# A change to a kernel

A Trainium2 kernel in Tile for eight cores. Each change is traced through the code before it is run; then its result is given, and at the end why.

## The inputs

From the reference program:

~~~python
kernel_name = 'mk_adaln_d1_jaxref_r4_eddf33'
~~~

The reference program's inputs, by name, type and shape, before any split over the cores:

~~~text
L0_attn_x: bfloat16 [16, 1024, 256]
L0_attn_q_w: bfloat16 [256, 256]
L0_attn_q_b: bfloat16 [256]
L0_attn_k_w: bfloat16 [256, 256]
L0_attn_k_b: bfloat16 [256]
L0_attn_v_w: bfloat16 [256, 256]
L0_attn_v_b: bfloat16 [256]
L0_attn_o_w: bfloat16 [256, 256]
L0_attn_o_b: bfloat16 [256]
L0_ffn_w_gate: bfloat16 [704, 256]
L0_ffn_w_up: bfloat16 [704, 256]
L0_ffn_w_down: bfloat16 [256, 704]
L0_c: bfloat16 [16, 256]
L0_wmod: bfloat16 [256, 1536]
~~~

## The kernel

This version passes the check below. Parts that the changes do not touch are left out, as marked.

~~~python
import numpy as np
import concourse.bass as bass
import concourse.tile as tile
from concourse import mybir
from contextlib import ExitStack
F32 = mybir.dt.float32
BF = mybir.dt.bfloat16
F16 = mybir.dt.float16
I32 = mybir.dt.int32
I16 = mybir.dt.int16
ACT = mybir.ActivationFunctionType
OP = mybir.AluOpType
X = mybir.AxisListType.X
D, H, HD, S, I = 256, 16, 16, 1024, 704
CR = 63
# ... lines 16 to 24 left out
def _consts(nc):
# ... lines 26 to 28 left out
    hi = ali.astype(np.float16)
    lo = (ali - hi.astype(np.float32)).astype(np.float16)
    kaug = np.zeros((2, 2, 16, 8, 512), np.float16)
    qaug = np.zeros((2, 16, 8, 512), np.float16)
    for h in range(H):
        for c in range(2):
            kaug[c, h % 2, 0, h // 2] = hi[h, 512 * c:512 * c + 512]
            kaug[c, h % 2, 1, h // 2] = lo[h, 512 * c:512 * c + 512]
# ... lines 37 to 41 left out
    B = -60000.0
    msk = np.stack([np.where(f > p, B, 0.0), np.where(f > p + 64, B, 0.0),
                    np.where(p > f, B, 0.0), np.where(p + 64 > f, B, 0.0)], 1)
    msk = np.concatenate([msk, msk], 0).astype(np.float16)
    i64 = np.concatenate([np.eye(64), np.eye(64)], 0).astype(np.float16)
    c = {}
    c["kaug"] = nc.inline_tensor(kaug, name="c_kaug")
    c["qaug"] = nc.inline_tensor(qaug, name="c_qaug")
    c["msk"] = nc.inline_tensor(msk, name="c_msk")
    c["i64"] = nc.inline_tensor(i64, name="c_i64")
    c["id32"] = nc.inline_tensor(np.eye(128, dtype=np.float32), name="c_id32")
    c["id16"] = nc.inline_tensor(np.eye(128, dtype=np.float16), name="c_id16")
    c["nid16"] = nc.inline_tensor((-np.eye(128)).astype(np.float16), name="c_nid16")
    return c
def kernel(tc, ins, outs):
    nc = tc.nc
    V, G, A, PE, SP = nc.vector, nc.gpsimd, nc.scalar, nc.tensor, nc.sync
    consts = _consts(nc)
    x_in, c_in = ins["L0_attn_x"], ins["L0_c"]
    out = outs[0]
    with ExitStack() as es:
# ... lines 63 to 72 stand in the diff
        cs = cp.tile([2, D], BF, name="cs")
        SP.dma_start(cs[:], c_in[:, :])
        xs = []
        for b in range(2):
            xt = cp.tile([128, 8, D], BF, name=f"xt{b}")
            xs.append(xt)
        def load_x(b, q):
            SP.dma_start(xs[b][:, 4 * q:4 * q + 4, :], x_in[b, 512 * q:512 * q + 512, :].rearrange("(t p) f -> p t f", p=128))
        load_x(0, 0)
        wm = cp.tile([128, 2, 6 * D], BF, name="wm")
        A.dma_start(wm[:], ins["L0_wmod"].rearrange("(k p) f -> p k f", p=128))
        id32 = cp.tile([128, 128], F32, name="id32")
        id16 = cp.tile([128, 128], F16, name="id16")
        nid16 = cp.tile([128, 128], F16, name="nid16")
        msk = cp.tile([128, 4, 128], F16, name="msk")
        i64 = cp.tile([128, 64], F16, name="i64")
        A.dma_start(id32[:], consts["id32"][:, :])
# ... lines 90 to 96 stand in the diff
        for i, nm in enumerate(("q", "k", "v")):
            SP.dma_start(bcol[:, i, :], ins[f"L0_attn_{nm}_b"].rearrange("(k p) -> p k", p=128))
        SP.dma_start(nid16[:], consts["nid16"][:, :])
        SP.dma_start(msk[:], consts["msk"][:, :, :])
        SP.dma_start(i64[:], consts["i64"][:, :])
        idb = cp.tile([128, 128], BF, name="idb")
        V.tensor_copy(idb[:], id16[:])
        zero = cp.tile([128, 136], F16, name="zero")
        V.memset(zero[:], 0.0)
        QA, KA, VA = {}, {}, {}
        def alloc_attn(b, c):
            qa = bp.tile([128, 8, 512], F16, name="QA", bufs=2)
            ka = bp.tile([128, 8, 512], F16, name="KA", bufs=3)
            va = bp.tile([128, 4, H, HD + 1], F16, name="VA", bufs=4)
            for j in range(2):
                SP.dma_start(qa[64 * j + 48:64 * j + 64, :, :], consts["qaug"][j, :, :, :])
                SP.dma_start(ka[64 * j + 48:64 * j + 64, :, :], consts["kaug"][c, j, :, :, :])
            G.memset(va[:, :, :, HD:HD + 1], 1.0)
            QA[b, c], KA[b, c], VA[b, c] = qa, ka, va
        ct = cp.tile([2, D], F32, name="ct")
        A.activation(ct[:], cs[:], ACT.Tanh, scale=0.5)
        V.scalar_tensor_tensor(ct[:], ct[:], 1.0, cs[:], op0=OP.add, op1=OP.mult)
        c2 = ct
        V.tensor_scalar(c2[:], ct[:], 128.0, None, op0=OP.mult)
        sT = cp.tile([128, 2, 2], F32, name="sT")
        p0 = ps([128, 2, 2])
        for k in range(2):
            PE.transpose(p0[:, k, :], c2[:, 128 * k:128 * k + 128], id32[0:2, 0:2])
        V.tensor_copy(sT[:], p0[:])
        sH = cp.tile([128, 2, 2], F16, name="sH")
        sL = cp.tile([128, 2, 2], F16, name="sL")
        V.tensor_copy(sH[:], sT[:])
        V.tensor_sub(sL[:], sT[:], sH[:])
        modT = cp.tile([128, 4, 2], F32, name="modT")
        for m in range(4):
            p0 = ps([128, 2])
            n = 0
            for k in range(2):
                for s_ in (sH, sL):
                    PE.matmul(p0[:], lhsT=wm[:, k, 128 * m:128 * m + 128], rhs=s_[:, k, :], start=n == 0, stop=n == 3)
                    n += 1
            V.tensor_scalar(modT[:, m, :], p0[:], 1.0 / 256, 1.0 if m >= 2 else 0.0, op0=OP.mult, op1=OP.add)
        ones = cp.tile([128, 128], F16, name="ones")
        V.memset(ones[:], 1.0)
        wT = {}
        def load_wT(nm):
            t = cp.tile([128, 2, D], BF, name=f"w{nm}T")
            p0 = ps([128, 2, D], BF)
            for k in range(2):
                for m in range(2):
                    PE.transpose(p0[:, k, 128 * m:128 * m + 128], wns[nm][:, m, 128 * k:128 * k + 128], idb[:])
            if nm == "q":
                A.activation(t[:], p0[:], ACT.Copy, scale=0.25)
            else:
                A.activation(t[:], p0[:], ACT.Copy)
# ... lines 152 to 154 left out
        bc32 = cp.tile([128, 3, 2], F32, name="bc32")
        V.tensor_copy(bc32[:], bcol[:])
        V.tensor_scalar(bc32[:, 0, :], bcol[:, 0, :], 0.25, None, op0=OP.mult)
        def ln_acc(mv, tiles, a, e):
            for i in range(a, e):
                st6 = wp.tile([128, 6], F32, name="st6", bufs=4)
                V.bn_stats(st6[:], tiles[i])
                V.bn_aggr(mv[:, i, :], st6[:])
        def ln_fin(mv, nt):
# ... lines 164 to 166 left out
            nb = wp.tile([128, 4], F32, name="lnb")
            V.tensor_scalar(v[:, :nt], mv[:, :nt, 1], 1e-5, None, op0=OP.add)
            V.tensor_scalar(y[:, :nt].bitcast(I32), v[:, :nt].bitcast(I32), 1, None, op0=OP.logical_shift_right)
            V.tensor_scalar(y[:, :nt].bitcast(I32), y[:, :nt].bitcast(I32), -1.0, float(0x5F3759DF), op0=OP.mult, op1=OP.add)
            for _ in range(3):
                V.tensor_tensor(a[:, :nt], y[:, :nt], y[:, :nt], op=OP.mult)
                V.scalar_tensor_tensor(a[:, :nt], a[:, :nt], -0.5, v[:, :nt], op0=OP.mult, op1=OP.mult)
                V.scalar_tensor_tensor(y[:, :nt], a[:, :nt], 1.5, y[:, :nt], op0=OP.add, op1=OP.mult)
            V.scalar_tensor_tensor(nb[:, :nt], mv[:, :nt, 0], -1.0, y[:, :nt], op0=OP.mult, op1=OP.mult)
            return y, nb
        qk_ready = set()
        used = [0, 0]
        def acq(k=0):
            while used[k] >= 2:
                yield
            used[k] += 1
        def rel(k=0):
            used[k] -= 1
        def qkv(b, hf):
            sc = nc.dram_tensor(f"sc{b}{hf}", [2, 2, 256, 512], F16)
            tl = [xs[b][:, 4 * hf + t, :] for t in range(4)]
            mv = wp.tile([128, 4, 2], F32, name="mv", bufs=4)
            ln_acc(mv, tl, 0, 2)
            yield
            ln_acc(mv, tl, 2, 4)
# ... lines 192 to 213 stand in the diff
            for nm, dst, i in (("k", KA[b, hf], 1), ("q", QA[b, hf], 0)):
                for m in range(2):
                    hi = wp.tile([128, 512], F16, name="hi", bufs=3)
                    lo = wp.tile([128, 512], F16, name="lo", bufs=3)
                    yield from acq()
                    p0 = ps([128, 512])
                    nn = 0
                    for s_ in (hH, hL):
                        for k in range(2):
                            PE.matmul(p0[:], lhsT=wT[nm][:, k, 128 * m:128 * m + 128], rhs=s_[:, k, :], start=nn == 0, stop=nn == 3)
                            nn += 1
# ... lines 225 to 238 stand in the diff
                p0 = ps([128, 2, D])
                for t in range(2):
                    for k in range(2):
                        o = 128 * (2 * t2 + t)
                        PE.matmul(p0[:, t, :], lhsT=hH[:, k, o:o + 128], rhs=wT["v"][:, k, :], start=k == 0, stop=k == 1)
                yield
                A.activation(VA[b, hf][:, 2 * t2:2 * t2 + 2, :, 0:HD], p0[:].rearrange("p t (h d) -> p t h d", d=HD), ACT.Copy)
                rel()
                yield
            qk_ready.add((b, hf))
        def max_ops(b, c, g):
            qa = QA[b, c]
            W = c + 1
            mx = wp.tile([128, 2, 4, W], F32, name=f"mx{c}", bufs=4)
            out_ = []
# ... lines 254 to 272 stand in the diff
                    V.tensor_copy(m16[:], mx[:].rearrange("p j t w -> p (j t w)"))
                else:
# ... lines 275 to 287 stand in the diff
            mx = wp.tile([128, 2, 2, 4, W], F32, name=f"mx{c}")
            for g2 in range(2):
                g = 2 * gg + g2
                for t in range(4):
                    for cc in range(W):
                        nk = 512 if cc < c else 128 * (t + 1)
                        for j in range(2):
                            o = 64 * j
                            p0 = xp.tile([128, 512], F32, name="xps")
                            last = cc == c
                            PE.matmul(p0[:, :nk], lhsT=qa[o:o + CR, g, 128 * t:128 * t + 128], rhs=KA[b, cc][o:o + CR, g, 0:nk],
                                      start=True, stop=not last, tile_position=(o, 0), skip_group_check=True)
                            if last:
                                for u in range(2):
                                    PE.matmul(p0[:, nk - 128 + 64 * u:nk - 64 + 64 * u], lhsT=msk[o:o + 64, 2 + u, :], rhs=i64[o:o + 64, :],
                                              start=False, stop=u == 1, tile_position=(o, 0), skip_group_check=True)
                            V.tensor_reduce(mx[:, j, g2, t, cc:cc + 1], p0[:, :nk], axis=X, op=OP.max)
            m16 = wp.tile([128, 16], F16, name="m16")
            if c == 0:
                V.tensor_copy(m16[:], mx[:].rearrange("p j g t w -> p (j g t w)"))
            else:
                V.tensor_tensor(m16[:].rearrange("p (j g t) -> p j g t", j=2, g=2), mx[:, :, :, :, 0], mx[:, :, :, :, 1], op=OP.max)
            pT = ps([16, 128])
            PE.matmul(pT[:], lhsT=m16[:], rhs=nid16[:], start=True, stop=True)
            mT = wp.tile([16, 128], F16, name="mT")
            V.tensor_copy(mT[:], pT[:])
            for j in range(2):
                SP.dma_start(qa[64 * j + CR:64 * j + CR + 1, 2 * gg:2 * gg + 2, :], mT[8 * j:8 * j + 8, :])
        Os, Ps, Abs = {}, {}, {}
        def qk_exp(b, c, g, kt):
            qa = QA[b, c]
            q0 = max(0, 128 * kt - 512 * c)
            n = 512 - q0
            ka = KA[b, kt // 4]
            kc = 128 * (kt % 4)
            sts = [stp.tile([128, 512], F32, name="sps") for j in range(2)]
            for j in range(2):
                o = 64 * j
                PE.matmul(sts[j][:, :n], lhsT=ka[o:o + 64, g, kc:kc + 128], rhs=qa[o:o + 64, g, q0:512],
                          start=True, stop=kt < 4 * c, tile_position=(o, 0), skip_group_check=True)
            if kt >= 4 * c:
                for u in range(2):
                    for j in range(2):
                        o = 64 * j
                        PE.matmul(sts[j][:, 64 * u:64 * u + 64], lhsT=msk[o:o + 64, u, :], rhs=i64[o:o + 64, :], start=False,
                                  stop=u == 1, tile_position=(o, 0), skip_group_check=True)
            pj = []
            for j in range(2):
                P = pp.tile([128, 512], BF, name="P")
                A.activation(P[:, :n], sts[j][:, :n], ACT.Exp)
                pj.append(P)
            Ps[b, c, g, kt] = pj
        def pv(b, c, g, kt):
            q0 = max(0, 128 * kt - 512 * c)
            if kt == 0:
                O = op.tile([128, 4, 2, HD + 1], F32, name="O")
                Os[b, c, g] = O
                PE.matmul(O[:].rearrange("p a b c -> p (a b c)"), lhsT=zero[:, 0:128], rhs=zero[:, 0:136], start=True, stop=False, skip_group_check=True)
            O = Os[b, c, g]
            pj = Ps.pop((b, c, g, kt))
            for j in range(2):
                for qt in range(q0 // 128, 4):
                    off = 128 * qt - q0
                    PE.matmul(O[:, qt, j, :], lhsT=pj[j][:, off:off + 128], rhs=VA[b, kt // 4][:, kt % 4, 2 * g + j, :],
                              start=False, stop=kt == 4 * c + qt, skip_group_check=True)
            if kt == 4 * c + 3:
                Ab = Abs[b, c]
                R = wp.tile([128, 4, 2], F32, name="R")
                V.reciprocal(R[:], O[:, :, :, HD])
                V.tensor_tensor(Ab[:, :, 32 * g:32 * g + 32].rearrange("p t (j d) -> p t j d", j=2), O[:, :, :, 0:HD],
# ... lines 358 to 396 stand in the diff
            yield
        NW = 2 * 88 * 2 + 6 * 32
        wall = cp.tile([128, 8, NW], F16, name="wall")
        def ffn_weights():
            wmine = cp.tile([128, NW], F16, name="wmine")
            G.memset(wmine[:], 0.0)
            for i, nm in enumerate(("gate", "up")):
                wn = wp.tile([88, D], BF, name="fwn")
                SP.dma_start(wn[:], ins[f"L0_ffn_w_{nm}"][:, :])
                wq = wp.tile([88, D], F16, name="fwq")
                yield from quant32(wn[:].rearrange("p (a e) -> p a e", e=16), wq[:].rearrange("p (a e) -> p a e", e=16), 88, 16)
                yield from acq()
                p0 = ps([128, 2, 88], F16)
                for k in range(2):
                    PE.transpose(p0[:, k, :], wq[:, 128 * k:128 * k + 128], id16[:88, :88])
                yield
                V.tensor_copy(wmine[:, 176 * i:176 * i + 176], p0[:].rearrange("p k n -> p (k n)"))
                rel()
                yield
# ... lines 416 to 422 stand in the diff
                P = 128 if k < 5 else 64
                PE.transpose(p0[:P, k, :], wq[:, 128 * k:128 * k + P], id16[:32, :32])
            yield
            V.tensor_copy(wmine[:, 352:352 + 160], p0[:, 0:5, :].rearrange("p k n -> p (k n)"))
            V.tensor_copy(wmine[:64, 512:544], p0[:64, 5, :])
            rel()
            yield
            stack = ExitStack()
            cc = stack.enter_context(tc.collective(replica_groups=[list(range(8))], shared_outs=[wall[:]], sems=1))
            (recv,) = cc.sems
            yield
            cc.remote_dma_broadcast_einops(wall[:], wmine[:], remote_sem=recv, repeat="R p f -> S p R f")
            for _ in range(12):
                yield
            cc.wait_inc(recv, 16, acquire=[wall[:]])
            stack.close()
            wall_ok[0] = True
            yield
        wall_ok = [False]
        def w_gu(i, k, q):
            return wall[:, 2 * q:2 * q + 2, 176 * i + 88 * k:176 * i + 88 * k + 88]
        rowmod, woG, boG = {}, [], []
        def rowmods():
            sHB = cp.tile([128, 2, 2, 128], F16, name="sHB")
            sLB = cp.tile([128, 2, 2, 128], F16, name="sLB")
            sH32 = cp.tile([128, 2, 2], F32, name="sH32")
            sL32 = cp.tile([128, 2, 2], F32, name="sL32")
            G.tensor_copy(sH32[:], sH[:])
            G.tensor_copy(sL32[:], sL[:])
            for k in range(2):
                for b in range(2):
                    G.tensor_scalar(sHB[:, k, b, :], ones[:], sH32[:, k, b:b + 1], None, op0=OP.mult)
                    G.tensor_scalar(sLB[:, k, b, :], ones[:], sL32[:, k, b:b + 1], None, op0=OP.mult)
            for b in range(2):
                for sec, nm in ((2, "ga"), (3, "sb"), (4, "cb"), (5, "gb")):
                    yield from acq()
                    p0 = ps([128, D])
                    n = 0
                    for k in range(2):
                        for s_ in (sHB, sLB):
                            PE.matmul(p0[:], lhsT=s_[:, k, b, :], rhs=wm[:, k, D * sec:D * sec + D], start=n == 0, stop=n == 3)
                            n += 1
                    yield
                    t = cp.tile([128, D], F32, name=f"{nm}{b}")
                    if nm == "sb":
                        A.activation(t[:], p0[:], ACT.Copy, scale=1.0 / 256)
# ... lines 469 to 476 stand in the diff
                        V.tensor_scalar(mg[:], mg[:], 0.25, None, op0=OP.max)
                        V.scalar_tensor_tensor(t[:], sg[:], -1.0, mg[:], op0=OP.add, op1=OP.mult)
                    rowmod[nm, b] = t
                    rel()
                    yield
            yield from acq()
            load_wT("o")
            rel()
            obr = cp.tile([1, D], BF, name="obr")
            SP.dma_start(obr[:], ins["L0_attn_o_b"][:].unsqueeze(0))
            one1 = cp.tile([1, 128], BF, name="one1")
            V.memset(one1[:], 1.0)
            bvB = cp.tile([128, 2, 128], BF, name="bvB")
            for k in range(2):
                G.tensor_scalar(bvB[:, k, :], ones[:], bc32[:, 2, k:k + 1], None, op0=OP.mult)
            yield from acq()
            pbo = ps([128, D])
            PE.matmul(pbo[:], lhsT=one1[:], rhs=obr[:], start=True, stop=False)
# ... lines 495 to 510 stand in the diff
                woG.append((hi, lo))
                yield
        def bcn(t, n):
            return t[:].unsqueeze(1).broadcast_to([128, n, D])
        def ffn(b, c, t0, n, pa=None, bk=0):
# ... lines 516 to 548 stand in the diff
            G.tensor_tensor(h2[:, :n], h2[:, :n], bcn(rowmod["sb", b], n), op=OP.add)
# ... lines 550 to 556 stand in the diff
            for t in range(n):
# ... lines 558 to 564 stand in the diff
            ym = bp.tile([128, 2, D], BF, name="ym", bufs=4)
            yms[b, c, t0] = ym
            hhs = {}
            def gu(t):
                hh = wp.tile([128, I], F16, name="hh", bufs=4)
                hhs[t] = hh
                for q in range(4):
                    yield from acq(bk)
                    pg = pa([128, 2, 176])
                    for i in range(2):
                        for k in range(2):
                            PE.matmul(pg[:, i, :].rearrange("p (r n) -> p r n", r=2), lhsT=xT[:, t, k, :], rhs=w_gu(i, k, q), start=k == 0, stop=k == 1)
                    yield
                    th = wp.tile([128, 176], F32, name="th")
                    A.activation(th[:], pg[:, 0, :], ACT.Tanh, scale=0.5)
                    V.scalar_tensor_tensor(th[:], th[:], 1.0, pg[:, 0, :], op0=OP.add, op1=OP.mult)
                    V.tensor_tensor(hh[:, 176 * q:176 * q + 176], th[:], pg[:, 1, :], op=OP.mult)
# ... lines 582 to 588 stand in the diff
                for k in range(6):
                    P = 128 if k < 5 else 64
                    PE.transpose(pT2[:P, k, :], hq[:, 128 * k:128 * k + P], id16[:])
# ... lines 592 to 598 stand in the diff
                p0 = pa([128, D])
                for k in range(6):
# ... lines 601 to 609 stand in the diff
                yield from rest(0)
            else:
                a, e = gu(1), rest(0)
                while a or e:
                    if a and next(a, 1):
                        a = None
                    if e and next(e, 1):
                        e = None
                    yield
                yield from rest(1)
            ready.append((b, c, t0, n))
        yms, ready = {}, []
        def gathers():
            while True:
                if not ready:
                    yield
                    continue
                b, c, t0, ns = ready.pop(0)
                ym = yms[b, c, t0]
                every = nc.dram_tensor(f"ev{b}{c}{t0}", [8, 128, ns * D], BF)
                stack = ExitStack()
                cc = stack.enter_context(tc.collective(replica_groups=[list(range(8))], shared_outs=[every[:, :, :]], sems=1))
                (recv,) = cc.sems
                yield
                cc.remote_dma_broadcast_einops(every[:, :, :], ym[:, :ns, :].rearrange("p t f -> p (t f)"), remote_sem=recv, repeat="R p f -> S R p f")
                for _ in range(10 if not tail[0] else 0):
                    yield
                cc.wait_inc(recv, 16, acquire=[every[:, :, :]])
                stack.close()
                r0 = 512 * c + 128 * t0
                for r in range(8):
                    SP.dma_start(out[2 * r + b, r0:r0 + 128 * ns, :].rearrange("(t p) f -> p t f", p=128), every[r, :, :].rearrange("p (t f) -> p t f", f=D))
                yield
        tail = [False]
        def run(*gens):
            for g_ in gens:
                yield from g_
        def waitfor(cond):
            while not cond():
                yield
        def lazy(f, *a):
            yield from f(*a)
        steps = [(b, c, g, kt) for b in range(2) for c in range(2) for g in range(8) for kt in range(4 * c + 4)]
        first = {}
        for i, (b, c, g, kt) in enumerate(steps):
            if kt == 0:
                first[b, c, g] = i
        LAT = 5
        load_x(0, 1)
        for _ in qkv(0, 0):
            pass
        load_x(1, 0)
# ... lines 662 to 728 stand in the diff
~~~

## The check

Each version is built for the chip and then run in the instruction-level simulator with its race detector on. The run must end, and the outputs must be finite and agree with the reference within bounds. A version can fail by a data race, a semaphore race, a deadlock, NaN or inf, wrong values, a read of memory that it has not written, or a refusal by the build. The simulator fills memory that was never written with NaN and refuses most reads of bytes that still belong to an earlier tile. Tile gives a tile its slot at its first write; tiles of one tag take their slots in the order in which the code first writes them, while other ready work may be reordered; a deadlock over slots is found when the kernel is built.

## Change 1, to the kernel above

~~~diff
--- before.py
+++ after.py
@@ -63,10 +63,10 @@
         cp = es.enter_context(tc.sbuf_pool(name="const", bufs=1))
         bp = es.enter_context(tc.sbuf_pool(name="batch", bufs=2))
         wp = es.enter_context(tc.sbuf_pool(name="work", bufs=2))
-        pp = es.enter_context(tc.sbuf_pool(name="pexp", bufs=10))
+        pp = es.enter_context(tc.sbuf_pool(name="pexp", bufs=6))
         stp = es.enter_context(tc.psum_pool(name="st", bufs=3))
         op = es.enter_context(tc.psum_pool(name="acc", bufs=1))
-        xp = es.enter_context(tc.psum_pool(name="mxp", bufs=2))
+        xp = es.enter_context(tc.psum_pool(name="mxp", bufs=1))
         mp = es.enter_context(tc.psum_pool(name="misc", bufs=2))
         def ps(shape, dt=F32):
             return mp.tile(shape, dt, name="mps", tag="mps")
@@ -90,7 +90,7 @@
         SP.dma_start(id16[:], consts["id16"][:, :])
         wns = {}
         for nm in ("k", "q", "v", "o"):
-            wn = wp.tile([128, 2, D], BF, name="wn", bufs=3)
+            wn = wp.tile([128, 2, D], BF, name="wn", bufs=2)
             (A if nm in "qk" else SP).dma_start(wn[:], ins[f"L0_attn_{nm}_w"].rearrange("(k p) f -> p k f", p=128))
             wns[nm] = wn
         bcol = cp.tile([128, 3, 2], BF, name="bcol")
@@ -192,22 +192,22 @@
             yield
             r, nb = ln_fin(mv, 4)
             hH = bp.tile([128, 2, 512], F16, name="hH")
-            hL = bp.tile([128, 2, 512], F16, name="hL")
-            n = wp.tile([128, 4, D], F32, name="h2", bufs=1)
+            hL = bp.tile([128, 2, 512], F16, name="hL", bufs=1)
+            nh = [wp.tile([128, 2, D], F32, name="hx", bufs=4) for _ in range(2)]
             for t in range(4):
-                G.tensor_scalar(n[:, t, :], tl[t], r[:, t:t + 1], nb[:, t:t + 1], op0=OP.mult, op1=OP.add)
+                G.tensor_scalar(nh[t // 2][:, t % 2, :], tl[t], r[:, t:t + 1], nb[:, t:t + 1], op0=OP.mult, op1=OP.add)
             yield
             yield
             for k in range(2):
                 yield from acq()
                 p0 = ps([128, 512])
                 for t in range(4):
-                    PE.transpose(p0[:, 128 * t:128 * t + 128], n[:, t, 128 * k:128 * k + 128], id32[:])
+                    PE.transpose(p0[:, 128 * t:128 * t + 128], nh[t // 2][:, t % 2, 128 * k:128 * k + 128], id32[:])
                 yield
                 h32 = wp.tile([128, 512], F32, name="h32")
+                A.activation(hH[:, k, :], p0[:], ACT.Identity, bias=modT[:, k, b:b + 1], scale=modT[:, 2 + k, b:b + 1])
                 A.activation(h32[:], p0[:], ACT.Identity, bias=modT[:, k, b:b + 1], scale=modT[:, 2 + k, b:b + 1])
                 rel()
-                V.tensor_copy(hH[:, k, :], h32[:])
                 G.tensor_sub(hL[:, k, :], h32[:], hH[:, k, :])
                 yield
             alloc_attn(b, hf)
@@ -225,14 +225,19 @@
                     yield
                     bias = bc32[:, i, m:m + 1]
                     A.activation(hi[:], p0[:], ACT.Identity, bias=bias)
-                    V.scalar_tensor_tensor(lo[:], p0[:], bias, hi[:], op0=OP.add, op1=OP.subtract)
+                    if (b, hf) == (0, 0):
+                        V.scalar_tensor_tensor(lo[:], p0[:], bias, hi[:], op0=OP.add, op1=OP.subtract)
+                    else:
+                        f32 = wp.tile([128, 512], F32, name="h32")
+                        A.activation(f32[:], p0[:], ACT.Identity, bias=bias)
+                        G.tensor_sub(lo[:], f32[:], hi[:])
                     rel()
                     SP.dma_start(sc[i, 0, 128 * m:128 * m + 128, :], hi[:])
                     SP.dma_start(sc[i, 1, 128 * m:128 * m + 128, :], lo[:])
                     yield
                 for s_, w in enumerate((0, 1, 0) if nm == "k" else (0, 0, 1)):
                     for j in range(2):
-                        SP.dma_start(dst[64 * j + 16 * s_:64 * j + 16 * s_ + 16, :, :],
+                        (A if (b, hf) == (0, 0) and j else SP).dma_start(dst[64 * j + 16 * s_:64 * j + 16 * s_ + 16, :, :],
                                      sc[i, w, :, :].rearrange("(g j d) c -> j d g c", j=2, d=16)[j])
             for t2 in range(2):
                 yield from acq()
@@ -254,19 +259,18 @@
             def op(t, cc):
                 nk = 512 if cc < c else 128 * (t + 1)
                 last = cc == c
-                pj = [xp.tile([128, 512], F32, name="xps") for j in range(2)]
+                px = xp.tile([128, 2, 512], F32, name="xps")
                 for j in range(2):
                     o = 64 * j
-                    PE.matmul(pj[j][:, :nk], lhsT=qa[o:o + CR, g, 128 * t:128 * t + 128], rhs=KA[b, cc][o:o + CR, g, 0:nk],
+                    PE.matmul(px[:, j, :nk], lhsT=qa[o:o + CR, g, 128 * t:128 * t + 128], rhs=KA[b, cc][o:o + CR, g, 0:nk],
                               start=True, stop=not last, tile_position=(o, 0), skip_group_check=True)
                 if last:
                     for u in range(2):
                         for j in range(2):
                             o = 64 * j
-                            PE.matmul(pj[j][:, nk - 128 + 64 * u:nk - 64 + 64 * u], lhsT=msk[o:o + 64, 2 + u, :], rhs=i64[o:o + 64, :],
+                            PE.matmul(px[:, j, nk - 128 + 64 * u:nk - 64 + 64 * u], lhsT=msk[o:o + 64, 2 + u, :], rhs=i64[o:o + 64, :],
                                       start=False, stop=u == 1, tile_position=(o, 0), skip_group_check=True)
-                for j in range(2):
-                    V.tensor_reduce(mx[:, j, t, cc:cc + 1], pj[j][:, :nk], axis=X, op=OP.max)
+                V.tensor_reduce(mx[:, :, t, cc], px[:, :, :nk], axis=X, op=OP.max)
             def fin0():
                 m16 = wp.tile([128, 8], F16, name="m16")
                 if W == 1:
@@ -275,13 +279,15 @@
                     V.tensor_tensor(m16[:].rearrange("p (j t) -> p j t", j=2), mx[:, :, :, 0], mx[:, :, :, 1], op=OP.max)
                 return m16
             def fin1(m16):
-                pT = xp.tile([8, 128], F32, name="xps")
+                pT = ps([8, 128])
                 PE.matmul(pT[:], lhsT=m16[:], rhs=nid16[:], start=True, stop=True)
+                return pT
+            def fin2(pT):
                 mT = wp.tile([8, 128], F16, name="mT")
                 V.tensor_copy(mT[:], pT[:])
                 for j in range(2):
                     SP.dma_start(qa[64 * j + CR:64 * j + CR + 1, g, :], mT[4 * j:4 * j + 4, :])
-            return [(op, t, cc) for t in range(4) for cc in range(W)], fin0, fin1
+            return [(op, t, cc) for t in range(4) for cc in range(W)], fin0, fin1, fin2
         def stage_max(b, c, gg):
             qa = QA[b, c]
             W = c + 1
@@ -358,39 +364,47 @@
                                 R[:].unsqueeze(3).broadcast_to([128, 4, 2, HD]), op=OP.mult)
         C22 = float(2 ** 22)
         def quant32(src, dst, P, nb):
-            mx = wp.tile([128, 44], F32, name="qmx", bufs=3)
-            rs = wp.tile([128, 44], F32, name="qrs", bufs=3)
+            mx = wp.tile([128, 32], F32, name="qmx", bufs=4)
+            rs = wp.tile([128, 32], F32, name="qrs", bufs=4)
             V.tensor_reduce(mx[:P, :nb], src, axis=X, op=OP.max, apply_absolute_value=True)
-            V.tensor_scalar(mx[:P, :nb], mx[:P, :nb], 1.0 / 6.0, 1e-12, op0=OP.mult, op1=OP.max)
+            yield
+            V.tensor_scalar(mx[:P, :nb], mx[:P, :nb], (1.0 + 2.0 ** -22) / 6.0, 1e-12, op0=OP.mult, op1=OP.max)
+            yield
             V.reciprocal(rs[:P, :nb], mx[:P, :nb])
-            V.tensor_scalar(rs[:P, :nb], rs[:P, :nb], 1.0 - 2.0 ** -22, None, op0=OP.mult)
-            y = wp.tile([128, 44, 16], F32, name="qy")
-            m = wp.tile([128, 44, 16], F32, name="qm")
-            q = wp.tile([128, 44, 16], F16, name="qq")
+            y = wp.tile([128, 32, 16], F32, name="qy", bufs=4)
+            m = wp.tile([128, 32, 16], F32, name="qm", bufs=4)
+            q = y
             G.tensor_tensor(y[:P, :nb], src, rs[:P, :nb].unsqueeze(2).broadcast_to([P, nb, 16]), op=OP.mult)
             yield
             yield
             V.tensor_scalar(m[:P, :nb].bitcast(I32), y[:P, :nb].bitcast(I32), 0x7F800000, None, op0=OP.bitwise_and)
+            yield
             V.tensor_scalar(m[:P, :nb], m[:P, :nb], 1.0, 1.5 * C22, op0=OP.max, op1=OP.mult)
-            V.tensor_tensor(y[:P, :nb], y[:P, :nb], m[:P, :nb], op=OP.add)
-            V.tensor_tensor(q[:P, :nb], y[:P, :nb], m[:P, :nb], op=OP.subtract)
+            G.tensor_tensor(y[:P, :nb], y[:P, :nb], m[:P, :nb], op=OP.add)
+            G.tensor_tensor(q[:P, :nb], y[:P, :nb], m[:P, :nb], op=OP.subtract)
             G.tensor_tensor(dst, q[:P, :nb], mx[:P, :nb].unsqueeze(2).broadcast_to([P, nb, 16]), op=OP.mult)
             yield
             yield
+            yield
         def quant16(src, dst, nb):
-            mx = wp.tile([128, 44], F32, name="hmx", bufs=3)
-            rs = wp.tile([128, 44], F32, name="hrs", bufs=3)
+            mx = wp.tile([128, 44], F32, name="hmx", bufs=4)
+            rs = wp.tile([128, 44], F32, name="hrs", bufs=4)
             V.tensor_reduce(mx[:, :nb], src, axis=X, op=OP.max, apply_absolute_value=True)
+            yield
             V.tensor_scalar(mx[:, :nb], mx[:, :nb], 1.0 / 6.0, 1e-12, op0=OP.mult, op1=OP.max)
+            yield
             V.reciprocal(rs[:, :nb], mx[:, :nb])
-            y = wp.tile([128, 44, 16], F16, name="hy", bufs=3)
-            m = wp.tile([128, 44, 16], F16, name="hm")
+            y = wp.tile([128, 44, 16], F16, name="hy", bufs=4)
+            m = wp.tile([128, 44, 16], F16, name="hm", bufs=4)
             G.tensor_tensor(y[:, :nb], src, rs[:, :nb].unsqueeze(2).broadcast_to([128, nb, 16]), op=OP.mult)
             yield
             yield
             V.tensor_scalar(m[:, :nb].bitcast(I16), y[:, :nb].bitcast(I16), 0x7C00, None, op0=OP.bitwise_and)
+            yield
             V.tensor_scalar(m[:, :nb], m[:, :nb], 1.0, 768.0, op0=OP.max, op1=OP.mult)
+            yield
             V.tensor_tensor(y[:, :nb], y[:, :nb], m[:, :nb], op=OP.add)
+            yield
             V.tensor_tensor(y[:, :nb], y[:, :nb], m[:, :nb], op=OP.subtract)
             G.tensor_tensor(dst, y[:, :nb], mx[:, :nb].unsqueeze(2).broadcast_to([128, nb, 16]), op=OP.mult)
             yield
@@ -416,7 +430,9 @@
             wn = wp.tile([32, I], BF, name="fwn2", bufs=1)
             SP.dma_start(wn[:], ins["L0_ffn_w_down"][:, :])
             wq = wp.tile([32, I], F16, name="fwq2", bufs=1)
-            yield from quant32(wn[:].rearrange("p (a e) -> p a e", e=16), wq[:].rearrange("p (a e) -> p a e", e=16), 32, 44)
+            for u in range(2):
+                sl = slice(352 * u, 352 * u + 352)
+                yield from quant32(wn[:, sl].rearrange("p (a e) -> p a e", e=16), wq[:, sl].rearrange("p (a e) -> p a e", e=16), 32, 22)
             yield from acq()
             p0 = ps([128, 6, 32], F16)
             for k in range(6):
@@ -469,8 +485,8 @@
                     elif nm == "cb":
                         A.activation(t[:], p0[:], ACT.Copy, scale=1.0 / 256, bias=1.0)
                     else:
-                        sg = wp.tile([128, D], F32, name="sg", bufs=1)
-                        mg = wp.tile([128, D], F32, name="mg", bufs=1)
+                        sg = wp.tile([128, D], F32, name="y0", bufs=3)
+                        mg = wp.tile([128, D], F32, name="y0", bufs=3)
                         A.activation(t[:], p0[:], ACT.Copy, scale=1.0 / 256)
                         V.tensor_scalar(sg[:], t[:], 0.0, 2.0, op0=OP.is_ge, op1=OP.mult)
                         V.scalar_tensor_tensor(mg[:], t[:], -1.0, t[:], op0=OP.mult, op1=OP.max)
@@ -495,16 +511,23 @@
             for k in range(2):
                 PE.matmul(pbo[:], lhsT=bvB[:, k, :], rhs=wT["o"][:, k, :], start=False, stop=k == 1)
             for b in range(2):
-                t = cp.tile([128, D], F32, name=f"boG{b}")
+                t = wp.tile([128, D], F32, name="y0", bufs=3)
                 V.tensor_tensor(t[:], pbo[:], rowmod["ga", b][:], op=OP.mult)
-                boG.append(t)
+                bh = cp.tile([1, D], F16, name=f"boH{b}")
+                bl = cp.tile([1, D], F16, name=f"boL{b}")
+                V.tensor_copy(bh[:], t[0:1, :])
+                V.tensor_sub(bl[:], t[0:1, :], bh[:])
+                hl = cp.tile([2, D], F16, name=f"boG{b}")
+                SP.dma_start(hl[0:1, :], bh[:])
+                SP.dma_start(hl[1:2, :], bl[:])
+                boG.append(hl)
             rel()
             yield
             for b in range(2):
                 hi = cp.tile([128, 2, D], F16, name=f"woH{b}")
                 lo = cp.tile([128, 2, D], F16, name=f"woL{b}")
                 for k in range(2):
-                    w32 = wp.tile([128, D], F32, name="w32", bufs=1)
+                    w32 = wp.tile([128, D], F32, name="y0", bufs=3)
                     G.tensor_tensor(w32[:], wT["o"][:, k, :], rowmod["ga", b][:], op=OP.mult)
                     V.tensor_copy(hi[:, k, :], w32[:])
                     G.tensor_sub(lo[:, k, :], w32[:], hi[:, k, :])
@@ -516,33 +539,35 @@
             pa = pa or ps
             Ab = Abs[b, c]
             x1 = bp.tile([128, 2, D], F32, name="x1", bufs=4)
-            G.tensor_tensor(x1[:, :n, :], xs[b][:, 4 * c + t0:4 * c + t0 + n, :], bcn(boG[b], n), op=OP.add)
             yield from acq(bk)
             pT = pa([128, 2, 2, 128], F16)
             for t in range(n):
                 for k in range(2):
                     PE.transpose(pT[:, t, k, :], Ab[:, t0 + t, 128 * k:128 * k + 128], id16[:])
             yield
-            aT = bp.tile([128, 2, 2, 128], F16, name="aT")
+            aT = bp.tile([128, 2, 2, 128], F16, name="aT", bufs=3)
             A.activation(aT[:, :n], pT[:, :n], ACT.Copy)
             rel(bk)
             yield
             yield from acq(bk)
             p0 = pa([128, 2, D])
             for t in range(n):
+                PE.matmul(p0[:, t, :], lhsT=idb[:], rhs=xs[b][:, 4 * c + t0 + t, :], start=True, stop=False)
+                PE.matmul(p0[:, t, :], lhsT=ones[0:2, :], rhs=boG[b][:], start=False, stop=False)
                 i = 0
                 for k in range(2):
                     for w in woG[b]:
-                        PE.matmul(p0[:, t, :], lhsT=aT[:, t, k, :], rhs=w[:, k, :], start=i == 0, stop=i == 3)
+                        PE.matmul(p0[:, t, :], lhsT=aT[:, t, k, :], rhs=w[:, k, :], start=False, stop=i == 3)
                         i += 1
             yield
-            V.tensor_tensor(x1[:, :n, :], p0[:, :n, :], x1[:, :n, :], op=OP.add)
+            A.activation(x1[:, :n, :], p0[:, :n, :], ACT.Copy)
             rel(bk)
+            yield
             mv = wp.tile([128, 4, 2], F32, name="mv", bufs=4)
             ln_acc(mv, [x1[:, t, :] for t in range(n)], 0, n)
             yield
             r, nb = ln_fin(mv, n)
-            h2 = wp.tile([128, 2, D], F32, name="hx", bufs=3)
+            h2 = wp.tile([128, 2, D], F32, name="hx", bufs=4)
             for t in range(n):
                 G.tensor_scalar(h2[:, t, :], x1[:, t, :], r[:, t:t + 1], nb[:, t:t + 1], op0=OP.mult, op1=OP.add)
             G.tensor_tensor(h2[:, :n], h2[:, :n], bcn(rowmod["cb", b], n), op=OP.mult)
@@ -550,7 +575,7 @@
             yield
             yield
             yield
-            xq = wp.tile([128, 2, D], F16, name="xq")
+            xq = wp.tile([128, 2, D], F16, name="xq", bufs=4)
             yield from quant32(h2[:, :n].rearrange("p t (a e) -> p (t a) e", e=16), xq[:, :n].rearrange("p t (a e) -> p (t a) e", e=16), 128, 16 * n)
             yield from acq(bk)
             pT = pa([128, 2, 2, 128], F16)
@@ -558,7 +583,7 @@
                 for k in range(2):
                     PE.transpose(pT[:, t, k, :], xq[:, t, 128 * k:128 * k + 128], id16[:])
             yield
-            xT = bp.tile([128, 2, 2, 128], F16, name="xT")
+            xT = bp.tile([128, 2, 2, 128], F16, name="xT", bufs=4)
             A.activation(xT[:, :n], pT[:, :n], ACT.Copy)
             rel(bk)
             yield
@@ -582,7 +607,7 @@
                     rel(bk)
                     yield
             def rest(t):
-                hq = wp.tile([128, I], F16, name="hq")
+                hq = hhs[t]
                 yield from quant16(hhs[t][:].rearrange("p (a e) -> p a e", e=16), hq[:].rearrange("p (a e) -> p a e", e=16), 44)
                 yield from acq(bk)
                 pT2 = pa([128, 6, 128], F16)
@@ -592,7 +617,7 @@
                 yield
                 hT = wp.tile([128, 6, 128], F16, name="hT")
                 A.activation(hT[:, 0:5, :], pT2[:, 0:5, :], ACT.Copy)
-                V.tensor_copy(hT[:64, 5, :], pT2[:64, 5, :])
+                A.activation(hT[:64, 5, :], pT2[:64, 5, :], ACT.Copy)
                 rel(bk)
                 yield
                 yield from acq(bk)
@@ -601,9 +626,10 @@
                     P = 128 if k < 5 else 64
                     PE.matmul(p0[:].rearrange("p (r n) -> p r n", r=8), lhsT=hT[:P, k, :], rhs=wall[:P, :, 352 + 32 * k:384 + 32 * k], start=k == 0, stop=k == 5)
                 yield
-                y0 = wp.tile([128, D], F32, name="y0")
-                V.scalar_tensor_tensor(y0[:], p0[:], 0.5, rowmod["gb", b][:], op0=OP.mult, op1=OP.mult)
+                y0 = wp.tile([128, D], F32, name="y0", bufs=3)
+                A.activation(y0[:], p0[:], ACT.Copy, scale=0.5)
                 rel(bk)
+                G.tensor_tensor(y0[:], y0[:], rowmod["gb", b][:], op=OP.mult)
                 G.tensor_tensor(ym[:, t, :], y0[:], x1[:, t, :], op=OP.add)
             yield from gu(0)
             if n == 1:
@@ -662,67 +688,84 @@
         load_x(1, 1)
         done_chunks = set()
         att = lambda b, c: (lambda: (b, c) in done_chunks)
-        streams = [
-            run(qkv(0, 1), waitfor(lambda: len(woG) == 2 and wall_ok[0]), waitfor(att(0, 0)), lazy(ffn, 0, 0, 0, 2), waitfor(att(0, 1)), lazy(qkv, 1, 1),
-                lazy(ffn, 0, 1, 0, 2), waitfor(att(1, 0)), lazy(ffn, 1, 0, 0, 2)),
-            run(rowmods(), ffn_weights(), waitfor(att(0, 0)), lazy(qkv, 1, 0), lazy(ffn, 0, 0, 2, 2), waitfor(att(0, 1)),
-                lazy(ffn, 0, 1, 2, 2), waitfor(att(1, 0)), lazy(ffn, 1, 0, 2, 2)),
-            gathers(),
-        ]
         maxq = []
         groups = [(b, c, g) for b in range(2) for c in range(2) for g in range(8)]
         gi = [0]
-        pend1 = []
+        pend1, pend2 = [], []
         def pull_group():
             b, c, g = groups[gi[0]]
             gi[0] += 1
-            ops, fin0, fin1 = max_ops(b, c, g)
+            ops, fin0, fin1, fin2 = max_ops(b, c, g)
             ln, S0 = 4 * c + 4, first[b, c, g]
             for k, o in enumerate(ops):
-                maxq.append([S0 - LAT - ln + (k + 1) * ln / len(ops), o, (fin0, fin1) if k == len(ops) - 1 else None])
+                maxq.append([S0 - LAT - ln + (k + 1) * ln / len(ops), o, (fin0, fin1, fin2) if k == len(ops) - 1 else None])
+        def max_fin():
+            while pend2:
+                f, pT = pend2.pop(0)
+                f(pT)
+                rel()
+            if pend1 and used[0] < 2:
+                f1, f2, m16 = pend1.pop(0)
+                used[0] += 1
+                pend2.append((f2, f1(m16)))
         def do_max(i):
-            while pend1:
-                f, m16 = pend1.pop(0)
-                f(m16)
-            while True:
-                if not maxq:
-                    if gi[0] == len(groups) or groups[gi[0]][:2] not in QA or groups[gi[0]][:2] not in qk_ready:
-                        return
-                    pull_group()
-                if maxq[0][0] > i:
-                    return
-                _, (f, t, cc), fin = maxq.pop(0)
-                f(t, cc)
-                if fin:
-                    pend1.append((fin[1], fin[0]()))
+            if not maxq:
+                if gi[0] == len(groups) or groups[gi[0]][:2] not in qk_ready:
+                    return False
+                pull_group()
+            if maxq[0][0] > i:
+                return False
+            _, (f, t, cc), fin = maxq.pop(0)
+            f(t, cc)
+            if fin:
+                pend1.append((fin[1], fin[2], fin[0]()))
+            return True
+        pro = run(rowmods(), ffn_weights(), qkv(0, 1))
+        k = 0
+        while do_max(-1):
+            max_fin()
+            for _ in range(4):
+                next(pro, None)
+        for _ in range(4):
+            max_fin()
+        for _ in pro:
+            pass
+        streams = [
+            run(waitfor(att(0, 0)), lazy(qkv, 1, 0), lazy(ffn, 0, 0, 0, 2), waitfor(att(0, 1)), lazy(qkv, 1, 1),
+                lazy(ffn, 0, 1, 0, 2), waitfor(att(1, 0)), lazy(ffn, 1, 0, 0, 2)),
+            run(waitfor(att(0, 0)), lazy(ffn, 0, 0, 2, 2), waitfor(att(0, 1)),
+                lazy(ffn, 0, 1, 2, 2), waitfor(att(1, 0)), lazy(ffn, 1, 0, 2, 2)),
+        ]
+        gat = gathers()
         with tc.manual_schedule(engines={mybir.EngineType.PE, mybir.EngineType.Activation, mybir.EngineType.DVE, mybir.EngineType.Pool}):
-            do_max(-1)
-            do_max(-1)
             prev = None
             for i, st_ in enumerate(steps):
                 b, c, g, kt = st_
                 if g == 0 and kt == 0:
                     Abs[b, c] = bp.tile([128, 4, D], F16, name="Ab")
+                sa, sb_ = streams if i % 2 else streams[::-1]
                 qk_exp(*st_)
+                next(sa, None)
                 do_max(i)
+                next(sb_, None)
+                max_fin()
                 if prev:
                     pv(*prev)
                     if prev[2:] == (7, 4 * prev[1] + 3):
                         done_chunks.add(prev[:2])
                 prev = st_
-                for g_ in streams if i % 2 else (streams[1], streams[0], streams[2]):
-                    next(g_, None)
+                next(sa, None)
+                do_max(i)
+                next(sb_, None)
+                next(gat)
             pv(*prev)
             done_chunks.add((1, 1))
             tail[0] = True
-            def pax(shape, dt=F32):
-                return xp.tile(shape, dt, name="xps")
-            ts = [ffn(1, 1, 0, 2), ffn(1, 1, 2, 2, pax, 1)]
-            live = streams[:2] + ts
-            for k in range(400):
+            live = streams + [ffn(1, 1, 0, 1), ffn(1, 1, 1, 1), ffn(1, 1, 2, 1), ffn(1, 1, 3, 1)]
+            for k in range(600):
                 live = [g_ for g_ in live if next(g_, 1) is None]
-                next(streams[2])
+                next(gat)
                 if not live and not ready:
                     break
             for k in range(3):
-                next(streams[2])
+                next(gat)
~~~

### Trace

1. The diff, hunk by hunk.
- Pools: `pexp` 10 to 6; `mxp` 2 to 1 buffer.
- `wn` 3 to 2 buffers.
- `qkv`: `hL` to 1 buffer; `n` becomes two `hx` tiles (4 buffers); `hH` is written by ScalarE straight from PSUM; `lo` through a new `h32` tile and GpSimd, except for (0,0); half of the (0,0) reads of `sc` move to the ScalarE queue.
- `max_ops`: one two-bank tile `px`; the transpose of the maxima moves to tag `mps`; `fin2` added.
- `quant32`/`quant16`: more yields, `q = y`, 4 buffers; `fwq2` in two halves of 22.
- `rowmods`: `sg`, `mg`, `w32` go to tag `y0` (3 buffers); `boG` becomes a two-row fp16 operand.
- `ffn`: residual and bias by matmul; `aT` 3, `xT` 4, `xq` 4, `hx` 4 buffers; `hq = hhs[t]`; `hT` evacuated by ScalarE only.
- Driver: prologue `pro`, two streams, throttled `do_max`/`max_fin`, tail with four `ffn(1,1,t0,1)`.

2. PSUM space. `px` is [128,2,512] fp32, 4 KiB, two banks. 3 + 1 + 2 + 2 = 8 banks, what the Trainium skill's PSUM page gives. Each matmul stays in its own `px[:, j]` bank, and the two row tiles (o = 0, 64) write different banks. SBUF: the large items nearly cancel (pexp -4096, old `h2` -4096, qy/qm +5120, xq/xT +4096, qq and hq -5632, and so on), so growth is small.

3. `wn` with two slots. The v load waits for k's transposes and the o load for q's. Those need `id16`, `idb` and `wns`: `id16`'s DMA precedes v and o on SP, `idb` is copied from `id16`, and the k and q loads go on the ScalarE queue. The order of the `load_wT` calls is left out; k and q both have slots at once, so either order frees them.

4. New operands. `ones[0:2, :]` is fp16 [2,128] and `boG[b]` fp16 [2,D], both rows written by `SP.dma_start(hl[0:1, :], bh[:])` and the line after it. The group in `ffn` starts with `idb` against `xs` (both BF, start=True); the rest use start=False, and the `aT` matmuls use stop=i == 3. In `p0[:, t, :]` the t=1 group starts only after the t=0 group has stopped, so cleared bits harm no open sum.

5. Quantising. `q = y` is an elementwise in-place subtract on the same bytes. `hq = hhs[t]` is written by the last `G.tensor_tensor(dst, ...)`, after `src` has been read by the product into `y`. The value is unchanged but for the 2^-22 factor moving from `rs` to `mx`.

6. Prologue. Group (0,0,0) has op times -8 to -5, the next -4 to -1, the third 0 upward, so `while do_max(-1)` makes eight trips. `pro` holds at most one `mps` slot and `max_fin` one, within `used[0] < 2`. Four further `max_fin` calls flush both lists.

7. Can `max_fin` starve? It needs `used[0] < 2` at one fixed point of each step, while two streams in `gu` alternate hold and free with two `next` calls per step. Four steps of slack exist. A late row would leave the scores without their maxima, a possible fault; the exact phase is hard to settle, so this stays open.

8. Tail. `live = streams + [ffn(1,1,0,1), ..., ffn(1,1,3,1)]`, call them F1 to F4, all with bk=0 and `pa = ps`: two `mps` slots for four generators. The streams get 128 `next` calls each over the 64 steps of chunk (1,1), and the last stream `ffn` needs some 54 plus waits after `qkv(1,1)` and `ffn(0,1,0,2)`, so they are most likely finished.

9. First trips. R1: F1, F2 acquire pT; F3, F4 blocked. R2: F1 and F2 write `aT`, `rel`; F3, F4 acquire. R3: F1, F2 find `used` = 2 and yield; F3 writes aT3; F4's aT4 needs a fourth slot of three, so it waits for aT1's reader. R4: F1 acquires; its p0 takes pT3's slot, which is freed because aT3 could be written. The matmul runs, aT1 is released and aT4 follows. Three buffers are just enough here.

10. Middle. The pairs (F1,F2) and (F3,F4) stay one round apart: c at R4 and R5, the `xq` transposes at R18 and R19. In `gu`, F1 acquires at R21, 24, 27, 30 and F3 at R22, 25, 28, 31. `quant16` starts at R32 and R33 with the same number of yields for both. `hh`, `hy`, `hm`, `xT`, `xq`, `qy` have four buffers, enough for the four.

11. Does `hT` have enough? The line `hT = wp.tile([128, 6, 128], F16, name="hT")` carries no `bufs`, and the pool is `name="work", bufs=2`: two slots. In `rest`: `yield from acq(bk)`, pT2, yield, write hT, `rel(bk)`, yield, `yield from acq(bk)`, matmuls reading hT.
- Round T: F1, F2 acquire pT2.
- T+1: F1 writes hT1, `rel`; F2 writes hT2, `rel`; F3 and F4 acquire and transpose into both `mps` slots.
- T+2: F1 and F2 see `used[0] >= 2` and yield. F3 issues `A.activation(hT[:, 0:5, :], pT2[:, 0:5, :], ACT.Copy)` into hT3, F4 the same into hT4; both call `rel`, which is only Python bookkeeping.
- T+3: F1 acquires and issues the matmuls of p0 reading hT1.

12. The waits at T+3. hT3 needs hT1's or hT2's slot, whose only readers are the p0 matmuls of F1 and F2. F1's p0 needs an `mps` slot, but both are held by F3's and F4's pT2, freed only once the activations into hT3 and hT4 have read them. Could a later order save it? `mps` tiles are first written in code order, so pT2 of F3 and F4 precede p0 of F1, and `hT` tiles likewise; PE and Activation also sit in `manual_schedule`. The ring is hT3 → F1's matmul → `mps` slot → hT3. Step 9 escaped by its third buffer; `hT` has no such spare.

13. Did the code before avoid this? It had two tail generators, the second with `pax` and its own count `used[1]`, each running one `rest` at a time: two hT tiles at most. Four generators on one tag are new.

14. Weighing. The cycle over `hT` and `mps` follows from the fixed round-robin order and would be met when the kernel is built, before any value. The starvation of step 7 is only possible and comes after. The remaining doubt is a stream still live in the tail that shifts the pairs. The forecast is a deadlock.

Verdict before the run: it deadlocks (chance of passing: 14 in 100).

### Result

The version deadlocked.

~~~text
concourse.bass_interp.DeadlockException: Deadlock detected!
Tile hT_7772 (needed by I-7773, InstActivation from kernel.py::619) is waiting for a slot of tag 'hT' (without tag= or offset=, a tile's tag is its name) of pool 'work' (bufs=2); all of that tag's slots are held by hT_7752, hT_7755.
Tile mps_7778 (needed by I-7779, InstMatmult from kernel.py::627) is waiting for a slot of tag 'mps' (without tag= or offset=, a tile's tag is its name) of pool 'misc' (bufs=2); all of that tag's slots are held by mps_7758, mps_7765.
If the tiles on a line above must be live at the same time, raise bufs= for their tag or give some of them another tag.
Core 0, ins I-7774, InstActivation from kernel.py::620 deadlocked waiting for instruction I-7773, InstActivation from kernel.py::619 to start in instruction I-7774
Core 0, ins I-7776, InstActivation from kernel.py::619 deadlocked waiting for instruction I-7774, InstActivation from kernel.py::620 to start in instruction I-7776
Core 0, ins I-7776, InstActivation from kernel.py::619 deadlocked waiting for instruction I-7773, InstActivation from kernel.py::619 to start in instruction I-7776
Core 0, ins I-7777, InstActivation from kernel.py::620 deadlocked waiting for instruction I-7773, InstActivation from kernel.py::619 to start in instruction I-7777
Core 0, ins I-7780, InstMatmult from kernel.py::627 deadlocked waiting for instruction I-7779, InstMatmult from kernel.py::627 to start in instruction I-7780
Core 0, ins I-7781, InstMatmult from kernel.py::627 deadlocked waiting for instruction I-7780, InstMatmult from kernel.py::627 to start in instruction I-7781
Core 0, ins I-7784, InstMatmult from kernel.py::627 deadlocked waiting for instruction I-7783, Ins
~~~

## Trying a fix

Steps 11 and 12 found it: `hT_7752` and `hT_7755` belong to F1 and F2, `mps_7758` and `mps_7765` are the pT2 tiles of F3 and F4, `hT_7772` is F3's and `mps_7778` F1's p0. A third `hT` slot, as `aT` has, breaks the ring; `fwq` pays with one buffer.

~~~diff
--- before.py
+++ after.py
@@ -418,5 +418,5 @@
                 wn = wp.tile([88, D], BF, name="fwn")
                 SP.dma_start(wn[:], ins[f"L0_ffn_w_{nm}"][:, :])
-                wq = wp.tile([88, D], F16, name="fwq")
+                wq = wp.tile([88, D], F16, name="fwq", bufs=1)
                 yield from quant32(wn[:].rearrange("p (a e) -> p a e", e=16), wq[:].rearrange("p (a e) -> p a e", e=16), 88, 16)
                 yield from acq()
@@ -616,5 +616,5 @@
                     PE.transpose(pT2[:P, k, :], hq[:, 128 * k:128 * k + P], id16[:])
                 yield
-                hT = wp.tile([128, 6, 128], F16, name="hT")
+                hT = wp.tile([128, 6, 128], F16, name="hT", bufs=3)
                 A.activation(hT[:, 0:5, :], pT2[:, 0:5, :], ACT.Copy)
                 A.activation(hT[:64, 5, :], pT2[:64, 5, :], ACT.Copy)
~~~

F3 fills the third `hT`, which frees its `mps` slot; F1's p0 then runs and its `hT` goes to F4. SBUF grows by 1536 - 512 = 1024 bytes per partition, while change 1 saved about 1152, so the total should fit. `fwq` is used serially. What remains is the starvation of step 7 or a value fault that the deadlock hid; a pass is likelier. Chance of passing: 80 in 100.

The patched version passed the check.

The run confirms that three `hT` slots break the ring and that the build accepts the space; the patched version was not run on a chip. The patch cures the fault for the check. With three slots F4's copy still waits, but only for F1's matmuls: F2's need the `mps` slot that F4's copy frees. The `up` weights now wait for the single `fwq` buffer. No run tested the `fwq` edit alone, so its need is not proven.

## Why change 1 failed

A tile waits at its first write for a slot of its tag, and a slot frees only after its tile's last access; the message shows which tiles wait and which hold the slots. `rel(bk)` lowers a Python count and frees no slot. Before the change, the tail added two `ffn` generators to the streams, the second on `pax` with its own count, so two `hT` slots were enough.

On a chip. The build stops while the instructions are being ordered, so no program exists and nothing reaches a chip.

The trace in hindsight. The forecast was right and reached by the real cause; steps 11 and 12 decided it. The rounds R18, R21 to R31 and R32 hold.

Step 8 rested on an estimate ("some 54", "most likely finished"); the result agrees with the pairs it allowed. Step 2's "growth is small" has the wrong sign: the printed tiles of change 1 add up to a saving of a little over 1 KiB per partition.

Step 9's finding that three `aT` buffers suffice is borne out for this check: the patched version keeps `bufs=3`, and `hT` now works the same way. Step 7's possible starvation of `max_fin` is in the patched version with the same lines and did not show in its run. Other timings were not run.

To carry over. When a change raises the number of generators that share one PSUM tag, count for each SBUF tile that evacuates that tag how many are live before their reader gets a PSUM slot, using the pool's default where no `bufs` is printed. A Python count that is lowered at the evacuation does not show that the destination has a slot.
